# A change to a kernel

A Trainium2 kernel in raw Bass. Each change is traced through the code before it is run; then its result is given, and at the end why.

## The inputs

From the reference program:

~~~python
kernel_name = 'mk_adaln_ffn_d4_seqx_r4_2f38bd'
~~~

The reference program's inputs, by name, type and shape:

~~~text
x: float32 [32, 64, 1024]
cond_128: float32 [32, 128]
fside_S_0: float32 [64]
L0_cond_W0: float32 [128, 128]
L0_cond_b0: float32 [128]
L0_cond_W1: float32 [128, 128]
L0_cond_b1: float32 [128]
L0_cond_W2: float32 [128, 8]
L0_cond_b2: float32 [8]
L0_cond_weight: float32 [8, 64, 64, 1]
L0_cond_bias_k: float32 [8, 64]
L0_ffn_route_w: float32 [8, 1024]
L0_ffn_A: float32 [8, 16, 1024]
L0_ffn_Bw: float32 [8, 1024, 16]
L1_cond_weight: float32 [64, 16, 9]
L1_cond_c_weight: float32 [64, 128]
L1_ffn_weight: float32 [1024, 1024]
L1_ffn_bias: float32 [1024]
L2_cond_weight: float32 [64, 16, 9]
L2_cond_c_weight: float32 [64, 128]
L2_ffn_base_w: float32 [1024, 1024]
L2_ffn_base_b: float32 [1024]
L2_ffn_A: float32 [64, 1024]
L2_ffn_B: float32 [16, 1024, 64]
L2_ffn_router_w: float32 [16, 1024]
L3_cond_W0: float32 [128, 128]
L3_cond_b0: float32 [128]
L3_cond_W1: float32 [128, 128]
L3_cond_b1: float32 [128]
L3_cond_W2: float32 [128, 8]
L3_cond_b2: float32 [8]
L3_cond_weight: float32 [8, 64, 64, 1]
L3_cond_bias_k: float32 [8, 64]
L3_ffn_gate_w: float32 [1024, 8]
L3_ffn_up_w: float32 [1024, 2048]
L3_ffn_down_w: float32 [2048, 1024]
L3_ffn_fc1_w: float32 [1024, 512]
L3_ffn_fc2_w: float32 [512, 1024]
L3_ffn_expert_w: float32 [512, 512]
L3_ffn_ln_gamma: float32 [1024]
L3_ffn_ln_beta: float32 [1024]
~~~

## The kernel

This version passes the check below. Parts that the changes do not touch are left out, as marked.

~~~python
from contextlib import ExitStack
import concourse.bass as bass
from concourse import mybir
F32 = mybir.dt.float32
F32R = mybir.dt.float32r
ALU = mybir.AluOpType
ACT = mybir.ActivationFunctionType
AX = mybir.AxisListType
P = 128
BATCH, CH, D = 32, 64, 1024
NT = BATCH * CH // P
KC = D // P
HALF = D // 2
QC = HALF // P
COND = 128
NK = 8
TAPS, PAD, GROUPS = 9, 4, 4
GI = CH // GROUPS
E0, R0 = 8, 16
# ... lines 20 to 27 left out
PACK = [("cT", BATCH), ("w0_0", P), ("w0_1", P), ("w1_0", P), ("w1_1", P), ("w2_0", NK), ("w2_1", NK), ("b0_0", 1), ("b0_1", 1),
        ("b1_0", 1), ("b1_1", 1), ("cw", 2 * CH)]
KR = BATCH + NK
# ... lines 31 to 50 left out
class Scope:
# ... lines 52 to 57 left out
    def banks(self, name, n):
        return [self.ctx.enter_context(self.nc.psum_tensor(f"{name}{i}", [P, HALF], F32)) for i in range(n)]
# ... lines 60 to 62 left out
    def sems(self, names):
        return [self.semaphore(n) for n in names.split()]
# ... lines 65 to 69 left out
    def clear(self):
        numbers = sorted(sem.num for sem in self.owned)
# ... lines 72 to 93 left out
    both, high, low = tmp[:, 0, 0:2 * n], tmp[:, 1, 0:2 * n], tmp[:, 2, 0:2 * n]
# ... lines 95 to 121 left out
LEAD = 8
SLOTS = LEAD + 1
LAG0 = 5
XS = 4
TURN_AT = {s: LEAD + s - 4 for s in range(4, 4 + NT - LEAD)}
# ... lines 127 to 130 left out
def turning(t):
    return t % 2 if t < LEAD else 0
def first_buffers(nc):
    def at(name, address, shape, dt=F32):
        return place(nc, UPPER, name, address, shape, dt)
    names = {"pack": at("cond_pack", 198592, [P, sum(n for _, n in PACK)]), "rows": at("cond_rows", 201376, [BATCH, 2 * NK + 2 * CH])}
    names["agg"] = at("mix_sums", 128960, [2 * BATCH, CH * CH])
    free = 162336
    for name, shape in (("bk", [KR, P + CH]), ("h0", [P, 2 * BATCH]), ("h1", [P, 2 * BATCH]), ("lg", [BATCH, 2, NK]), ("ex", [BATCH, 2, NK]),
                        ("att", [BATCH, 2, KR]), ("m", [BATCH, 2]), ("z", [BATCH, 2]), ("rz", [BATCH, 2]), ("attT", [KR, 2 * BATCH]),
                        ("ctx12", [BATCH, 2 * CH]), ("bias3", [BATCH, CH]), ("scb", [P, KC]), ("den", [P, KC]), ("quo", [P, KC]),
# ... lines 142 to 150 left out
    names["hp"] = at("h_in", 224096, [P, SLOTS, P + E0])
    names["h"], names["wh"], names["whT"] = at("h_mixed", 190656, [P, P + E0]), at("wh", 191200, [P, P]), at("whT", 191712, [P, P])
    names["small"] = at("l0_small", 192224, [P, 24])
    return names
def phase_first(nc, K, A, SC):
    with ExitStack() as ctx:
        s_ = Scope(nc, ctx)
        buf = first_buffers(nc)
        pack, rows, agg, bk, h0, h1, lg, ex, att, m2, z, rz, attT, ctx12, bias3, scb, den, quo, scb127, tmp, xT, hp, h, wh, whT, small = [
            buf[n] for n in ("pack rows agg bk h0 h1 lg ex att m z rz attT ctx12 bias3 scb den quo scb127 tmp xT hp h wh whT small").split()]
        kern, wa, wb, X, Xs = K["kern"], K["l0_wa"], K["l0_wb"], K["X"] + [buf["X"]], K["Xs"] + [buf["Xs"]]
        x = K["y1T"][:].rearrange("p t k j -> p t (k j)")
        raw = x[:, LEAD:LEAD + KC, :]
        cut, at_ = {}, 0
        for name, n in PACK:
            cut[name] = pack[:, at_:at_ + n]
            at_ += n
# ... lines 168 to 173 stand in the diff
        (pm,) = s_.banks("pmix", 1)
        po = s_.banks("po", 2)
        pv = s_.banks("pv", 2)
        in_mm, mid_mm = (pm, pv[0]), (po[0], po[1])
        (pack_loaded, rows_loaded, kern_loaded, att_zeroed, ident_zeroed, ident_made, ones_made, desc_made, zeroed, edges, ctx_mm, ctx_out,
         mlp, gelus, mlp_step, exps, att_turned, bias_mm, bias0_out, bias3_out, agg_mm, agg_out, suma_mm, suma_out,
         w_step, rounded, turned, taken, scb_turned, scb_out) = s_.sems(
            "pack_loaded rows_loaded kern_loaded att_zeroed ident_zeroed ident_made ones_made desc_made mats_zeroed edges_zeroed ctx_mm "
            "ctx_out mlp_mm gelus mlp_step exps att_turned bias_mm bias0_out bias3_out agg_mm agg_out suma_mm suma_out "
            "w_step w_rounded w_turned w_taken scb_turned scb_out")
# ... lines 184 to 192 stand in the diff
        fc1T = A["fc1T"].rearrange("(l p) h -> p l h", p=P)
        block = s_.block()
        @block.sync
        def _(sp):
# ... lines 197 to 214 stand in the diff
                    sp.wait_ge(x1_made, 2 * (s + 1))
                    sp.dma_start(SC["x1"][s], x[:, s, :]).then_inc(x1_stored[s % 4], 16)
                    for c in SPLIT_AT.get(s, ()):
                        sp.wait_ge(turned, 2 * (c + 1))
                        x_in(LEAD + c)
                t = s if s < AHEAD else s - 1
                if s != AHEAD:
                    sp.wait_ge(x1_stored[t % 4], 16 * (t // 4 + 1))
                    if t >= XS:
                        sp.wait_ge(conv_done, 2 * (t - XS + 1))
                    elif t == XS - 1:
                        sp.wait_ge(h_mm, LEAD)
# ... lines 227 to 229 left out
        def _(pool):
            pool.memset(att[:], 0.0).then_inc(att_zeroed, 1)
            pool.memset(K["ident"][:], 0.0).then_inc(ident_zeroed, 1)
            pool.memset(K["ones"][:], 1.0).then_inc(ones_made, 1)
# ... lines 234 to 239 left out
            pool.wait_ge(ctx_out, 1)
            for i in range(2):
                pool.dma_start(SC["ctx"][i], ctx12[:, i * CH:(i + 1) * CH]).then_inc(stored_ctx, 16)
            pool.wait_ge(bias3_out, 1)
            pool.dma_start(SC["bias3"], bias3[:]).then_inc(stored_bias, 16)
            pool.wait_ge(agg_out, 8)
            for i in range(2):
                pool.dma_start(SC["mats"][i], agg[i * BATCH:(i + 1) * BATCH, :]).then_inc(stored_agg, 16)
            pool.wait_ge(zeroed, 1)
            pool.wait_ge(stored_agg, 32)
            src = SC["mats"][0].rearrange("(t b) (i o) -> b i t o", b=2, i=CH)
            for b in range(2):
                half = slice(b * CH, (b + 1) * CH)
                pool.dma_start(K["mats0"][half, :, half], src[b]).then_inc(mats_loaded, 16)
# ... lines 254 to 256 left out
            pool.wait_ge(h_mm, LEAD + 1)
            pool.dma_start(K["fcA"][:], fc1T[:, :, 0:4 * P]).then_inc(K["fc_loaded"], 16)
            pool.wait_ge(h_mm, LEAD + 3)
            pool.dma_start(K["exp"][:], A["L3_ffn_expert_w"].rearrange("(l p) m -> p l m", p=P)).then_inc(K["fc_loaded"], 16)
            pool.wait_ge(h_mm, NT)
# ... lines 262 to 267 left out
        def _(pe):
            def turn_x(t):
                pe.wait_ge(x_loaded[t % LEAD], 16 * (t // LEAD + 1))
                if t == 0:
                    pe.wait_ge(ident_made, 1)
                if t == LEAD:
                    pe.wait_ge(taken, 2 * KC)
                for i in range(2):
                    if t >= 1:
                        pe.wait_ge(xT_made, 2 * (t - 1) + i + 1)
                    for j in range(4):
                        k = 4 * i + j
                        last = pe.transpose(pt[i][:, j * P:(j + 1) * P], x[:, t, k * P:(k + 1) * P], K["ident"][:])
# ... lines 281 to 289 stand in the diff
                last.then_inc(h_mm, 1)
            def weight(c):
                pe.wait_ge(rounded, c + 1)
                for i in range(2):
                    if c:
                        pe.wait_ge(taken, 2 * (c - 1) + i + 1)
                    else:
                        pe.wait_ge(xT_made, 2 * LEAD)
                    for j in range(4):
                        k = 4 * i + j
                        last = pe.transpose(pt[i][:, j * P:(j + 1) * P], raw[:, c, k * P:(k + 1) * P], K["ident"][:])
                    last.then_inc(turned, 1)
            def turn_scales():
                for c in range(KC):
                    pe.transpose(pv[c // 4][:, (c % 4) * P:(c % 4 + 1) * P], scb127[:, c:c + 1].to_broadcast([P, P]),
                                 K["ident"][:]).then_inc(scb_turned, 1)
            def conv(t, b):
                if b == 0:
                    if t == 0:
                        pe.wait_ge(K["taps_loaded"], 16 * 4)
                        pe.wait_ge(scb_out, 2)
                    pe.wait_ge(X_loaded[t % XS], 16 * KC * (t // XS + 1))
                    pe.wait_ge(Xs_made, 2 * (t + 1))
                if t >= 1:
                    pe.wait_ge(y_made, 2 * (t - 1) + b + 1)
                conv_windows(pe, pv[b][:], K["taps"][0], X[t % XS], Xs[t % XS], b).then_inc(conv_done, 1)
            def early_latent(n):
                if n == 0:
                    pe.wait_ge(K["fc_loaded"], 16 * 4)
                    pe.wait_ge(xT_made, 2 * NT)
                for l in range(NLAT):
                    last = pe.matmul(pt[n][:], K["fcA"][:, l, n * P:(n + 1) * P], K["exp"][:, l, :], start=l == 0, stop=l == NLAT - 1)
                last.then_inc(early_mm, 1)
            pe.wait_ge(pack_loaded, 16)
# ... lines 324 to 365 stand in the diff
                if s < NT:
                    pe.wait_ge(hp_made, s + 1)
                    if s >= 1:
                        pe.wait_ge(route, RS * (s - 1) + 1)
                        pe.wait_ge(whT_made, s)
# ... lines 371 to 376 stand in the diff
                if s in HEAD_AT:
                    head(HEAD_AT[s])
                if s == LAG0 - 2:
                    turn_scales()
                if s in TURN_AT:
                    turn_x(TURN_AT[s])
                for c in SPLIT_AT.get(s, ()):
                    weight(c)
                if 0 <= s - 1 < NT:
# ... lines 386 to 391 stand in the diff
                        pe.matmul(po[i][:], whT[:], wb[:, i * HALF:(i + 1) * HALF], start=True, stop=True).then_inc(o_mm, 1)
                if s < NT:
                    pe.wait_ge(wh_made, s + 1)
                    if s >= 1:
                        pe.wait_ge(whT_made, s)
                    pe.transpose(pm[:, 2 * P:3 * P], wh[:], K["ident"][:]).then_inc(wh_turned, 1)
                if NT <= s < NT + EARLY:
                    early_latent(s - NT)
        @block.scalar
        def _(act):
            def turned_x(t):
                for i in range(2):
                    act.wait_ge(xT_mm, 2 * t + i + 1)
                    if t >= 2 and i == 0:
                        act.wait_ge(h_mm, t if t > LEAD else t - 1)
                    act.copy(xT[turning(t)][:, 4 * i:4 * i + 4, :], pt[i][:].rearrange("k (p o) -> k p o", p=4)).then_inc(xT_made, 1)
            def head_out(t):
                act.wait_ge(h_mm, t + 1)
# ... lines 410 to 444 stand in the diff
                t = s - LAG0 + 1
                if 0 <= t < NT:
                    act.wait_ge(X_loaded[t % XS], 16 * KC * (t // XS + 1))
                    if t >= XS:
                        act.wait_ge(conv_done, 2 * (t - XS + 1))
                    if t == 0:
                        act.wait_ge(edges, 2 * XS)
                    shift_windows(act, Xs[t % XS], X[t % XS], Xs_made)
                if s in TURN_AT:
                    turned_x(TURN_AT[s])
                for c in SPLIT_AT.get(s, ()):
                    for i in range(2):
                        act.wait_ge(turned, 2 * c + i + 1)
                        act.copy(K["cbT"][:, 4 * i:4 * i + 4, c * P:(c + 1) * P],
                                 pt[i][:].rearrange("p (k o) -> p k o", k=4)).then_inc(taken, 1)
                if s < NT:
                    act.wait_ge(wh_turned, s + 1)
                    if s >= 1:
                        act.wait_ge(o_mm, 2 * s)
                    act.copy(whT[:], pm[:, 2 * P:3 * P]).then_inc(whT_made, 1)
                t = {NT - 1: NT - 2, NT + 1: NT - 1}.get(s)
                if t:
                    act.wait_ge(x1_stored[t % 4], 16 * (t // 4 + 1))
                    act.wait_ge(conv_done, 2 * (t - XS + 1))
                    load_windows(act, SC["x1"], t, X[t % XS], X_loaded[t % XS], range(1, KC, 2))
                n = s - NT - 1
                if 0 <= n < EARLY:
                    act.wait_ge(early_mm, n + 1)
                    act.wait_ge(m_mm, NT)
                    act.copy(K["g_out"][:, n, :], pt[n][:]).then_inc(early_out, 1)
# ... lines 475 to 478 left out
        def _(dve):
# ... lines 480 to 490 left out
            def weight_round(c):
                dve.tensor_scalar(raw[:, c, :], raw[:, c, :], quo[:, c:c + 1], ROUND, ALU.mult, ALU.add).then_inc(w_step, 1)
                dve.wait_ge(w_step, W0 + QUOTS + c + 2)
                dve.tensor_scalar(raw[:, c, :], raw[:, c, :], ROUND, None, ALU.subtract).then_inc(rounded, 1)
            def conv_out(t, b):
                dve.wait_ge(conv_done, 2 * t + b + 1)
# ... lines 497 to 499 left out
                dve.tensor_tensor(K["y1T"][:, t, :, b * CH:(b + 1) * CH], pv[b][:].rearrange("k (p c) -> k p c", p=KC),
# ... lines 501 to 508 left out
            dve.tensor_tensor(ctx12[:], pv[1][0:BATCH, 0:2 * CH], fside, ALU.add).then_inc(ctx_out, 1)
            dve.wait_ge(mlp, 6)
            dve.tensor_tensor(lg[:].rearrange("b i k -> b (i k)"), pm[0:BATCH, 0:2 * NK], b2, ALU.add).then_inc(mlp_step, 1)
            dve.wait_ge(mlp_step, 1)
            dve.tensor_reduce(m2[:].unsqueeze(2), lg[:], AX.X, ALU.max).then_inc(mlp_step, 1)
            dve.wait_ge(mlp_step, 2)
            dve.tensor_tensor(lg[:], lg[:], m2[:].unsqueeze(2).to_broadcast([BATCH, 2, NK]), ALU.subtract).then_inc(mlp_step, 1)
            dve.wait_ge(exps, 1)
            dve.tensor_reduce(z[:].unsqueeze(2), ex[:], AX.X, ALU.add).then_inc(mlp_step, 1)
            dve.wait_ge(mlp_step, 4)
            dve.reciprocal(rz[:], z[:]).then_inc(mlp_step, 1)
            dve.wait_ge(mlp_step, 5)
            dve.wait_ge(att_zeroed, 1)
# ... lines 522 to 527 stand in the diff
                dve.tensor_copy(K["bias0"][half, :], pm[half, 0:BATCH].rearrange("o (t b) -> o b t", b=2)[:, b]).then_inc(bias0_out, 1)
            dve.tensor_copy(bias3[:], pm[0:BATCH, 2 * CH:3 * CH]).then_inc(bias3_out, 1)
            edge(Xs[XS - 1])
# ... lines 531 to 540 stand in the diff
                t = s - LAG0
                if t >= 0:
                    conv_out(t, 0)
                if s < NT:
                    at = RS * s
                    dve.wait_ge(m_mm, s + 1)
                    dve.scalar_tensor_tensor(out=h[:], in0=K["sumA"][:], scalar=K["bias0"][:, s:s + 1], in1=pm[:, 0:P + E0],
                                             op0=ALU.mult, op1=ALU.add).then_inc(route, 1)
                    dve.wait_ge(route, at + 1)
                    logits = h[:, P:P + E0]
                    dve.tensor_reduce(m, logits, AX.X, ALU.max).then_inc(route, 1)
                    dve.wait_ge(route, at + 2)
                    dve.scalar_tensor_tensor(out=key, in0=logits, scalar=m, in1=K["desc"][:, E2 - E0:E2], op0=ALU.is_ge,
                                             op1=ALU.mult).then_inc(route, 1)
                    dve.wait_ge(route, at + 3)
                    dve.tensor_reduce(kmax, key, AX.X, ALU.max).then_inc(route, 1)
                    dve.wait_ge(route, at + 4)
                    dve.tensor_scalar(gain, key, kmax, m, ALU.is_equal, ALU.mult).then_inc(route, 1)
                    dve.wait_ge(route, at + 5)
                    if s >= 1:
                        dve.wait_ge(wh_turned, s)
                    dve.tensor_tensor(wh[:].rearrange("p (e r) -> p e r", e=E0), h[:, 0:P].rearrange("p (e r) -> p e r", e=E0),
                                      gain.unsqueeze(2).to_broadcast([P, E0, R0]), ALU.mult).then_inc(wh_made, 1)
                    dve.wait_ge(wh_made, s + 1)
                    dve.sem_inc(route, 1)
                if t >= 0:
                    conv_out(t, 1)
                    dve.wait_ge(y_made, 2 * (t + 1))
                    dve.tensor_reduce(K["top"][:, t, :].unsqueeze(2), K["y1T"][:, t, :, :], AX.X, ALU.max,
                                      apply_absolute_value=True).then_inc(topped, 1)
                if s == LAG0 - 1:
                    dve.wait_ge(scb_turned, KC)
                    for i in range(2):
                        dve.tensor_copy(K["scb_row"][:, i * HALF:(i + 1) * HALF], pv[i][:]).then_inc(scb_out, 1)
                if 0 <= s - 1 < NT:
                    slot = x[:, s - 1, :]
                    for i in range(2):
# ... lines 578 to 583 stand in the diff
    rows = out.rearrange("k (p c) -> k p c", p=KC)
    for g in range(GROUPS):
        cols = rows[:, :, g * GI:(g + 1) * GI]
        pe.matmul(cols, x[:, b * GROUPS + g, :], taps[0][:, g, :], start=True, stop=False)
        last = pe.matmul(cols, xs[:, b * GROUPS + g, :], taps[1][:, g, :], start=False, stop=True)
    return last
def load_windows(sp, dram, t, dst, sem, parts=range(KC)):
    view = dram.rearrange("t (n c) (p k) -> t p c n k", n=2 * GROUPS, p=KC)
    for p in parts:
        sp.dma_start(dst[p * GI:(p + 1) * GI, :, :], view[t, p]).then_inc(sem, 16)
def shift_windows(act, xs, x, sem):
    act.copy(xs[0:CH, :, 0:P - 1], x[0:CH, :, 1:P]).then_inc(sem, 1)
    act.copy(xs[CH:P, :, 1:P], x[CH:P, :, 0:P - 1]).then_inc(sem, 1)
# ... lines 597 to 611 left out
def l0_buffers(s_):
# ... lines 613 to 617 left out
    names["l0_wb"] = s_.sb("l0_wb", [P, D])
    names["taps0"] = [s_.sb(f"taps0{i}", [P, GROUPS, P]) for i in range(2)]
    names["bias0"], names["sumA"] = s_.sb("bias0", [P, NT]), s_.sb("sumA", [P, P + E0])
    s_.sb("l0_locals", [P, SMALL - NT - P - E0 + 4 * D + D])
    names["l0_wa"] = s_.sb("l0_wa", [P, KC, P + E0])
# ... lines 623 to 632 left out
def l1_buffers(s_):
# ... lines 634 to 646 left out
    names["pf"], names["pv"] = s_.banks("pf", 2), s_.banks("pw", 2)
    return names
def phase_l1(nc, K, A, SC, s_, buf, ahead):
    y, X, Xs = K["y1T"], K["X"], K["Xs"]
    base_hi, base_lo = K["l2_base"]
    x1, x2, bias, y2, stage, mag, peak, row, tmp, pf, pv, pt, pb, pg = [buf[n] for n in (
        "x1 x2 bias y2 stage mag peak row tmp pf pv pt pb pg").split()]
# ... lines 654 to 658 left out
    (bias_loaded, base_loaded, kept, mag_made, peaked, turned, quoted, spread, scaled, rounded, z_hi, z_lo, f_mm, xb, x2_part, x2_made,
     Xs_made, conv_done, y2_made, base_rounded, base_rest, g_mm, g_out) = s_.sems(
# ... lines 661 to 672 left out
    def shift_tile(act, t):
        act.wait_ge(X_loaded[t % 3], 16 * KC * (t // 3 + 1))
        if t >= 3:
            act.wait_ge(conv_done, 2 * (t - 2))
        shift_windows(act, Xs[t % 3], X[t % 3], Xs_made)
    def conv_half(pe, t, b):
        if b == 0:
            pe.wait_ge(X_loaded[t % 3], 16 * KC * (t // 3 + 1))
            pe.wait_ge(Xs_made, 2 * (t + 1))
        if t >= 1:
            pe.wait_ge(y2_made, 2 * (t - 1) + b + 1)
        conv_windows(pe, pv[b][:], K["taps"][1], X[t % 3], Xs[t % 3], b).then_inc(conv_done, 1)
# ... lines 685 to 687 left out
    def conv_out_half(dve, t, b):
        dve.wait_ge(conv_done, 2 * t + b + 1)
# ... lines 690 to 693 left out
        dve.tensor_tensor(y2[:, t % 2, :, b * CH:(b + 1) * CH], pv[b][:].rearrange("k (p c) -> k p c", p=KC),
# ... lines 695 to 698 left out
    def sync(sp):
        sp.dma_start(bias[:], A["L1_ffn_bias"].partition_broadcast(P)).then_inc(bias_loaded, 16)
# ... lines 701 to 706 left out
        def windows_in(t):
            sp.wait_ge(x2_stored[t % 2], 16 * (t // 2 + 1))
            if t >= 3:
                sp.wait_ge(conv_done, 2 * (t - 2))
            load_windows(sp, SC["x2"], t, X[t % 3], X_loaded[t % 3])
        for s in range(NT):
# ... lines 713 to 715 left out
            if 0 <= t < KC:
                if t:
                    sp.wait_ge(base_rest, t)
                sp.dma_start(stage[:], A["l2_base"][:, t, :]).then_inc(base_loaded, 16)
# ... lines 720 to 729 left out
    def gpsimd(pool):
        ahead["tables"](pool)
# ... lines 732 to 745 left out
    def scalar(act):
        def high(t):
# ... lines 748 to 750 left out
            act.copy(z[t][0][:], y[:, t, :, :]).then_inc(z_hi, 1)
# ... lines 752 to 759 left out
        def latent_out(n):
            act.wait_ge(g_mm, n + 1 - EARLY)
            act.wait_ge(g_stored[n % 2], 16 * (n // 2))
            act.copy(gout[:, n % 2, :], pg[n % 2][:]).then_inc(g_out, 1)
# ... lines 764 to 780 left out
        for s in range(2, NT):
# ... lines 782 to 801 left out
            if 0 <= k < KC:
                act.wait_ge(base_loaded, 16 * (k + 1))
                act.wait_ge(z_lo, k + 1)
                act.copy(base_hi[:, k, :], stage[:]).then_inc(base_rounded, 1)
# ... lines 806 to 814 left out
    def vector(dve):
# ... lines 816 to 859 left out
        def scaled_out(t, h):
            half = slice(h * HALF, (h + 1) * HALF)
# ... lines 862 to 869 left out
        def residual(t, h):
            half = slice(h * HALF, (h + 1) * HALF)
# ... lines 872 to 948 left out
    def tensor(pe):
# ... lines 950 to 965 left out
        def product(t, h):
            if t >= 1:
                pe.wait_ge(x2_part, 2 * (t - 1) + h + 1)
            for k in range(KC):
                last = split_product(pe, pf[h][:], [v[:, k, :] for v in z[t]],
                                     [K["cbT"][:, k, h * HALF:(h + 1) * HALF]], k == 0, k == KC - 1)
# ... lines 972 to 1029 left out
    return dict(sync=sync, gpsimd=gpsimd, scalar=scalar, vector=vector, tensor=tensor, conv=conv, conv_out=conv_out,
                shift_tile=shift_tile, store_y2=store_y2, turned=turned, peaked=peaked, scaled=scaled, conv_done=conv_done,
                y2_made=y2_made, y2_stored=y2_stored, x2_stored=x2_stored, x2_made=x2_made, x2_part=x2_part, base_rest=base_rest, f_mm=f_mm, y2=y2)
def l2_buffers(nc, s_):
# ... lines 1034 to 1072 left out
    names["rT"] = [both(f"pair_rT{i}", (LAST, TABLES)[i], [P, HALF], 4 * HALF) for i in range(2)]
# ... lines 1074 to 1080 left out
    names["ea"], names["tr"], names["po"] = s_.banks("l2_ea", 2), s_.banks("l2_tr", 2), s_.banks("l2_po", 4)
# ... lines 1082 to 1095 left out
def l3_buffers(nc, s_):
# ... lines 1097 to 1103 left out
    names["x3b"], names["act_f"] = at("l3_x3b", slot(0), [P, 2, D]), at("hidden", slot(5), [P, 2, HALF])
# ... lines 1105 to 1114 left out
    names["pu"] = s_.ctx.enter_context(nc.psum_tensor("pu", [P, 4 * HALF], F32))
    names["pd"] = [s_.banks(f"pd{v}_", 2) for v in range(2)]
    return names
def phase_l2(nc, K, A, SC, s_, buf, first, prior):
    B, B_raw, y2s, y2, war, blank, lg, below, every, pos, expert_of, ids, G, Gd, res, brow, brow_raw, bias_tmp, val, taken, pick = [buf[n] for n in (
        "B B_raw y2s y2 war blank lg below every pos expert_of ids G Gd res brow brow_raw bias_tmp val taken pick").split()]
    half_tmp, rT, eo, x3, d, mats, bias3, y3, y3h, y, y_raw, ea, tr, po = [buf[n] for n in (
        "half_tmp rT eo x3 d mats bias3 y3 y3h y y_raw ea tr po").split()]
# ... lines 1123 to 1129 left out
    po = [po[0:2], po[2:4]]
    out_banks = [ea, po[1]]
    py = [ea, tr]
# ... lines 1133 to 1137 left out
    (war_loaded, tables_step, blank_stored, r_mm, routed_out, y2_hi, y2_lo, base_mm, x3p_made, bias_zeroed, bias_loaded, bias_hi, bias_lo,
     ones_cut, gate_hi, gate_lo, ids_made, route, exps, rank_mm, val_stored, B_top, B_half, B_rest) = s_.sems(
        "l2_war_loaded route_tables blank_stored router_mm router_out y2_hi y2_lo base_mm x3_base l2_bias_zeroed l2_bias_loaded l2_bias_hi "
        "l2_bias_lo ones_cut gate_hi gate_lo pair_ids route_step exp_done rank_mm pairs_stored l2_B_top l2_B_half l2_B_rest")
    (row_ids, twice, tr_mm, r_hi, r_lo, eo_mm, eo_act, eo_dve, mats_zeroed, d_first, x3_made, y_mm, y3_made, y3_hi, y3_lo) = s_.sems(
        "row_ids pair_twice pair_turned rT_hi rT_lo expert_mm expert_out_act expert_out_dve mats3_zeroed delta_first x3_made y3_mm y3_made "
        "y3_hi y3_lo")
    def chunk(c):
        return slice(c * HALF, (c + 1) * HALF)
    def rows_of(g):
        return min(4, NEXP - 4 * g)
    def load_war(act):
        act.dma_start(war[:], A["l2_war"]).then_inc(war_loaded, 16)
# ... lines 1151 to 1153 left out
    def first_y2_high(act):
        for c in range(2):
            act.wait_ge(y_loaded[c], 16)
            act.copy(y2s[0][:, chunk(c)], y2[:, chunk(c)]).then_inc(y2_hi, 1)
# ... lines 1158 to 1180 left out
    def router_out(act, t):
# ... lines 1182 to 1186 left out
        act.copy(lg[:, t, :], ea[t % 2][:, R2:R2 + E2]).then_inc(routed_out, 1)
        act.copy(res[:, t, :], ea[t % 2][:, 0:R2]).then_inc(routed_out, 1)
    def all_expert_rows(eng):
        for b, sem in enumerate(eo_stored):
            eng.wait_ge(sem, 16 * len(range(b, NEXP, 4)))
# ... lines 1192 to 1195 left out
    def sync(sp):
# ... lines 1197 to 1209 left out
        def B_in(q):
            sp.dma_start(B_raw[:, 2 * q:2 * q + 2, :], A["l2_B"][:, 2 * q:2 * q + 2, :]).then_inc(B_loaded[q // 2], 16)
# ... lines 1212 to 1224 left out
        sp.wait_ge(prior["conv_done"], 2 * (NT - 2))
        for row in (brow_raw[0:1, :], brow_raw[BR - 1:BR, :], bias_tmp[BR - 1:BR, :]):
            sp.dma_start(row, A["L2_ffn_base_b"].partition_broadcast(1)).then_inc(bias_loaded, 16)
# ... lines 1228 to 1243 left out
        sp.wait_ge(prior["conv_done"], 2 * (NT - 1))
# ... lines 1245 to 1299 left out
    def gpsimd(pool):
        pool.wait_ge(prior["base_rest"], KC)
        pool.memset(brow_raw[:], 0.0).then_inc(bias_zeroed, 1)
        pool.wait_ge(prior["conv_done"], 2 * NT)
# ... lines 1304 to 1336 left out
    def scalar(act):
        def y2_high(t, c):
            act.wait_ge(y_loaded[c], 16 * (t + 1))
            act.wait_ge(base_mm, 2 * (t - 1) + c + 1)
            act.copy(y2s[0][:, chunk(c)], y2[:, chunk(c)]).then_inc(y2_hi, 1)
        def B_split(e):
# ... lines 1343 to 1348 left out
            act.copy(half_tmp[R2:P, :], B_raw[R2:P, e, :]).then_inc(B_half, 1)
            act.copy(B[0:R2, e, :], B_raw[0:R2, e, :]).then_inc(B_top, 1)
        def pair_rows_twice(g):
# ... lines 1352 to 1355 left out
            act.copy(Gd[:, g % 2, 0:n, :, :], G[:, g % 3, 0:n, 0:R2].unsqueeze(2).to_broadcast([P, n, 2, R2])).then_inc(twice, 1)
        def r_high(g):
# ... lines 1358 to 1361 left out
            act.copy(rT[g % 2][0][:, 0:n], tr[g % 2][:, 0:n]).then_inc(r_hi, 1)
        def expert_out(i):
# ... lines 1364 to 1366 left out
            act.copy(eo[i % 4][:, 0:HALF], out_banks[i % 2][0][:]).then_inc(eo_act, 1)
# ... lines 1368 to 1375 left out
        act.wait_ge(K["l2_loaded"], 16)
        act.copy(K["gate_s"][:, :, 0, :], K["gate"][:]).then_inc(gate_hi, 1)
        act.copy(K["ones_r"][:], K["ones"][:]).then_inc(ones_cut, 1)
# ... lines 1379 to 1382 left out
        act.copy(brow[:], brow_raw[:]).then_inc(bias_hi, 1)
# ... lines 1384 to 1389 left out
        act.activation(ex[:], ex[:], ACT.Exp).then_inc(exps, 1)
        act.wait_ge(route, 11)
        act.activation(e2[:], e2[:], ACT.Exp).then_inc(exps, 1)
# ... lines 1393 to 1416 left out
        for s in range(9):
# ... lines 1418 to 1420 left out
            for t in mixed_tiles(s):
                act.wait_ge(y3_made, 2 * (t + 1))
                if t < NT // 2:
# ... lines 1424 to 1427 left out
                    act.copy(y[0][:, :, cols], y_raw[:, :, cols]).then_inc(y3_hi, 1)
                else:
                    if NT // 2 + 2 <= t < NT - 2:
                        act.wait_ge(y3_stored[t % 2], 32 * ((t - NT // 2) // 2))
                    act.copy(y3h[y3_slot(t)][:], y3[y3_slot(t)][:]).then_inc(y3_hi, 1)
# ... lines 1433 to 1440 left out
    def vector(dve):
# ... lines 1442 to 1444 left out
        def base_out(t):
# ... lines 1446 to 1449 left out
            for h in range(2):
                dve.tensor_tensor(x3[t][:, chunk(h)], po[t % 2][h][:], x3[t][:, chunk(h)], ALU.add).then_inc(x3p_made, 1)
# ... lines 1452 to 1454 left out
        def spread(small):
            return small.unsqueeze(2).to_broadcast([P, NT, E2])
# ... lines 1457 to 1549 left out
        def expert_out(i):
# ... lines 1551 to 1553 left out
            dve.tensor_copy(eo[i % 4][:, HALF:D], out_banks[i % 2][1][:]).then_inc(eo_dve, 1)
# ... lines 1555 to 1642 left out
    def tensor(pe):
        def base_part(t, k, h):
            return split_product(pe, po[t % 2][h][:], [v[:, k * P:(k + 1) * P] for v in y2s],
# ... lines 1646 to 1659 left out
        def base_bias(t):
# ... lines 1661 to 1663 left out
            for h in range(2):
                last = pe.matmul(po[t % 2][h][:], K["ones_r"][0:BR, :], brow[:, chunk(h)], start=False, stop=True)
# ... lines 1666 to 1692 left out
        def expert_tile(i):
# ... lines 1694 to 1700 left out
            for h in range(2):
                for part in range(2):
                    last = pe.matmul(out_banks[i % 2][h][:], rT[g % 2][part][:, n * P:(n + 1) * P],
                                     B[:].rearrange("p e o -> p (e o)")[:, bass.ds(at + h * HALF, HALF)], start=part == 0, stop=part == 1)
# ... lines 1705 to 1756 left out
    return dict(sync=sync, gpsimd=gpsimd, scalar=scalar, vector=vector, tensor=tensor, y_ready=y_ready, y3_stored=y3_stored,
                x3b_stored=x3b_stored, x3p_made=x3p_made, y3_made=y3_made,
                ahead=dict(war=load_war, y2_load=load_first_y2, y2_high=first_y2_high, y2_low=first_y2_low, tables=make_tables,
# ... lines 1760 to 1765 left out
def phase_l3(nc, K, A, SC, out, s_, buf, prior):
    HT = NT // 2
    TOK = HT * P
    NB = TOK // HALF
# ... lines 1770 to 1776 left out
    pu = [pu_all[:, q * HALF:(q + 1) * HALF] for q in range(2 * NB)]
# ... lines 1778 to 1780 left out
    up_hi, up_lo, dn_hi, dn_lo, up_mm, relu, squared, h_hi, h_lo, dn_mm, added = s_.sems(
        "up_hi up_lo down_hi down_lo up_mm relu squared hid_hi hid_lo down_mm added")
    g_mm, gT_made, g_turned, g_out, topped, g_summed = s_.sems(
        "gate_mm gateT_made gate_turned gate_out gate_topped gate_summed")
    gamma_loaded, eps_set, centred, ssq_made, rooted, inverted, weighed, out_made = s_.sems(
# ... lines 1786 to 1788 left out
    def first_raw(sp, i):
        sp.dma_start(raw[i][:], tile_of(A["up"], i)).then_inc(up_loaded[i], 16)
    def mixed_stored(eng):
        for sem in x3b_stored:
            eng.wait_ge(sem, 16 * NT // 4)
        for sem in y3_stored:
            eng.wait_ge(sem, 32 * NT // 4)
    def first_up_hi(act, i):
        act.wait_ge(up_loaded[i], 16)
        act.copy(up[i][0][:], raw[i][:]).then_inc(up_hi, 1)
# ... lines 1799 to 1820 left out
    def sync(sp):
        for stored in K["g_stored"]:
            sp.wait_ge(stored, 16 * KC // 2)
        def pair(g, j, u, lat, asked=False):
            ups, downs, c = (SC["g2"], A["fc2"], 2 * j - NINT) if lat else (A["up"], A["down"], 2 * j)
# ... lines 1826 to 1831 left out
        for half in range(2):
            for r in range(2):
                pair(NPAIR * half + r, r, r, False, asked=half == 0 and r == 0)
            if half == 0:
                sp.wait_ge(y3_stored[1], 32 * NT // 4)
                sp.dma_start(gamma[:], A["L3_ffn_ln_gamma"].partition_broadcast(P)).then_inc(gamma_loaded, 16)
# ... lines 1838 to 1842 left out
    def gpsimd(pool):
        def load_y(g):
            for sem in y3_stored:
                pool.wait_ge(sem, 32 * NT // 4)
            for n in range(NB):
                pool.wait_ge(up_mm, Q * (g + 1) - NB + 1 + n)
                for part in range(2):
                    cols = slice(n * HALF, (n + 1) * HALF)
                    pool.dma_start(y[part][:, :, cols], SC["y3"][part][:, :, cols]).then_inc(y_loaded[n], 16)
        def add_beta(half):
            for sem in x3b_stored:
                pool.wait_ge(sem, 16 * NT // 4)
            for T in range(HT * half, HT * (half + 1)):
                pool.dma_start(tile_of(SC["x3b"], T), A["L3_ffn_ln_beta"].partition_broadcast(P), accum_op=ALU.add).then_inc(beta_added[half], 16)
        def body(g, u, use, half, front, back, lat=False, lat_back=False, first=False, end=False):
# ... lines 1858 to 1872 left out
    def scalar(act):
        def up_part(g, i):
            act.wait_ge(up_loaded[i], 16 * (g + 1))
            act.wait_ge(up_mm, Q * g + (ORDER.index(NB * i + NB - 1 if i else 1) + 1 if isinstance(g, int) and g == 1 else NB * (i + 1)))
            act.copy(up[i][0][:], raw[i][:]).then_inc(up_hi, 1)
        def dn_part(u, use, i):
            act.wait_ge(dn_loaded[u][i], 16 * use)
            act.copy(dn[u][i][0][:], raw[i][:]).then_inc(dn_hi, 1)
# ... lines 1881 to 1896 left out
        def body(g, u, use, half, front, back, lat=False, lat_back=False, first=False, end=False):
# ... lines 1898 to 1910 left out
            def turn_gate(n):
# ... lines 1912 to 1914 left out
                act.copy(gT[:, n * HALF:(n + 1) * HALF], pd[n][0][0:2 * EG, :]).then_inc(gT_made, 1)
# ... lines 1916 to 1918 left out
            for k, q in enumerate(ORDER if opening else range(Q)):
                i, cols = q // NB, slice((q % NB) * HALF, (q % NB + 1) * HALF)
# ... lines 1921 to 1925 left out
                if lat:
                    act.copy(hid[u][0][:, i, cols], pu[q]).then_inc(h_hi, 1)
                else:
# ... lines 1929 to 1934 left out
                    act.copy(hid[u][0][:, i, cols], act_f[:, k % 2, :]).then_inc(h_hi, 1)
# ... lines 1936 to 1944 left out
    def vector(dve):
# ... lines 1946 to 1949 left out
        def add(g, t, half, lat_back, first, end):
            dve.wait_ge(dn_mm, HT * g + 2 * (t + 1) if end else HT * (g + 1) + t + 1)
            T = HT * half + t
            for h in range(2):
                part, bank = acc[:, t, h * HALF:(h + 1) * HALF], pd[t % 2][h][:]
# ... lines 1955 to 1991 left out
        def body(g, u, use, half, front, back, lat=False, lat_back=False, first=False, end=False):
# ... lines 1993 to 2010 left out
            for k, q in enumerate(ORDER if opening else range(Q)):
                if front:
                    i, cols = q // NB, slice((q % NB) * HALF, (q % NB + 1) * HALF)
# ... lines 2014 to 2026 left out
    def tensor(pe):
# ... lines 2028 to 2032 left out
        def upward(g, q, half):
# ... lines 2034 to 2037 left out
            for k in range(KC):
                last = split_product(pe, pu[q], [w[:, k * P:(k + 1) * P] for w in up[i]],
                                     [v[:, k, n * HALF:(n + 1) * HALF] for v in y], k == 0, k == KC - 1)
            last.then_inc(up_mm, 1)
        def downward(g, u, t):
# ... lines 2043 to 2047 left out
            for h in range(2):
                for i in range(2):
                    last = split_product(pe, pd[t % 2][h][:], [w[:, i, t * P:(t + 1) * P] for w in hid[v]],
                                         [w[:, h * HALF:(h + 1) * HALF] for w in dn[v][i]], i == 0, i == 1)
            last.then_inc(dn_mm, 1)
        def downward_both(g, t):
# ... lines 2054 to 2060 left out
            for h in range(2):
                for n in range(4):
                    v, i = n // 2, n % 2
                    last = split_product(pe, pd[t % 2][h][:], [w[:, i, t * P:(t + 1) * P] for w in hid[v]],
                                         [w[:, h * HALF:(h + 1) * HALF] for w in dn[v][i]], n == 0, n == 3)
            last.then_inc(dn_mm, 2)
        def body(g, u, use, half, front, back, lat=False, lat_back=False, first=False, end=False):
# ... lines 2068 to 2070 left out
            def gate_block(n):
                y_there(pe, n, half)
                for k in range(KC):
                    cols = slice(n * HALF, (n + 1) * HALF)
# ... lines 2075 to 2118 left out
def build(nc, A, out):
    SC = {}
    for name, shape in (("bias3", (BATCH, CH)), ("g", (NLAT, P, KC, P)), ("x1", (NT, P, D)), ("x2", (NT, P, D)),
                        ("y2T", (NT, P, D)), ("x3b", (NT, P, D))):
        SC[name] = nc.dram_tensor("scratch_" + name, shape, F32).ap()
    SC["ctx"] = [nc.dram_tensor(f"scratch_ctx{i}", (BATCH, CH), F32).ap() for i in range(2)]
    SC["mats"] = [nc.dram_tensor(f"scratch_mats{i}", (BATCH, CH * CH), F32).ap() for i in range(2)]
    SC["y3"] = [nc.dram_tensor(f"scratch_y3_{part}", (P, KC, NT // 2 * P), F32).ap() for part in ("hi", "lo")]
    SC["pairs"] = nc.dram_tensor("scratch_pairs", ((NEXP + 1) * P, RW), F32).ap()
    SC["eo"] = nc.dram_tensor("scratch_expert_out", (PAIRS, D), F32).ap()
    SC["g2"] = SC["g"].rearrange("c p k j -> c p (k j)")
    with ExitStack() as ctx:
        s = Scope(nc, ctx)
        K = dict(ident=s.sb("ident", [P, P]))
        with ExitStack() as shared:
            K["ones"] = Scope(nc, shared).sb("ones", [P, P])
        K["ones_r"], K["desc"], K["gate"] = s.sb("ones_r", [P, P], F32R), s.sb("desc", [P, E2]), s.sb("gate", [P, KC, EG])
        K["gate_s"] = s.sb("gate_pair", [P, KC, 2, EG], F32R)
        with ExitStack() as shared:
# ... lines 2138 to 2144 stand in the diff
        K["setup_stored"] = s.sems("ctx_stored bias3_stored agg_stored setup_kept mats0_loaded")
        with ExitStack() as shared:
            K["kern"] = Scope(nc, shared).sb("mix_kernels", [KR, CH * CH])
        with ExitStack() as shared:
            K.update(persistent_buffers(Scope(nc, shared)))
        with ExitStack() as shared:
            K.update(l0_buffers(Scope(nc, shared)))
# ... lines 2152 to 2158 stand in the diff
        z_one = [place(nc, UPPER, f"z_one_{part}", 194496 + 4 * D * i, [P, KC, P], F32R) for i, part in enumerate(("hi", "lo"))]
        with ExitStack() as both:
            s23 = Scope(nc, both)
            with ExitStack() as shared:
                buf1 = l1_buffers(Scope(nc, shared)) | {"z_one": z_one}
            with ExitStack() as shared:
                buf2 = l2_buffers(nc, Scope(nc, shared))
            buf3 = l3_buffers(nc, s23) | low3
            K["y"], K["y_raw"] = buf2["y"], buf2["y_raw"]
            first, prior = {}, {}
            two = phase_l2(nc, K, A, SC, s23, buf2, first, prior)
            three = phase_l3(nc, K, A, SC, out, s23, buf3, two)
            first.update(three["first"])
            prior.update(phase_l1(nc, K, A, SC, s23, buf1, two["ahead"]))
# ... lines 2173 to 2201 left out
def lay_out(i):
# ... lines 2203 to 2221 left out
    a["cond_rows"] = c(np.tile(np.concatenate([b2, fside])[None, :], (BATCH, 1)))
    bk = [np.asarray(i[f"L{L}_cond_bias_k"]) for L in "03"]
    kern = [np.asarray(i[f"L{L}_cond_weight"])[..., 0].transpose(0, 2, 1).reshape(NK, CH * CH) for L in "03"]
    a["bias_k"] = np.zeros((KR, P + CH), np.float32)
    a["bias_k"][0:NK, 0:P] = np.concatenate([bk[0], bk[0]], axis=1)
    a["bias_k"][BATCH:KR, P:] = bk[1]
    a["mix_kernels"] = np.zeros((KR, CH * CH), np.float32)
    a["mix_kernels"][0:NK], a["mix_kernels"][BATCH:KR] = kern
# ... lines 2230 to 2241 left out
    wa = np.concatenate([np.asarray(i["L0_ffn_A"]).reshape(E0 * R0, D), np.asarray(i["L0_ffn_route_w"])])
    a["l0_wa"] = chunks(feat(wa).T)
    a["l0_wb"] = c(feat(np.asarray(i["L0_ffn_Bw"]).transpose(0, 2, 1))).reshape(P, D)
# ... lines 2245 to 2256 left out
def kernel(**inputs):
# ... lines 2258 to 2268 left out
    return np.asarray(result).reshape(BATCH, CH, KC, P).transpose(0, 1, 3, 2).reshape(BATCH, CH, D)
~~~

## The check

Each version is built for the chip and then run in the instruction-level simulator with its race detector on. The run must end, and the outputs must be finite and agree with the reference within bounds. A version can fail by a data race, a semaphore race, a deadlock, NaN or inf, wrong values, a read of memory that it has not written, or a refusal by the build. The simulator fills memory that was never written with NaN and refuses most reads of bytes that still belong to an earlier tile.

## Change 1, to the kernel above

~~~diff
--- before.py
+++ after.py
@@ -168,6 +168,7 @@
         b2, fside = rows[:, 0:2 * NK], rows[:, 2 * NK:2 * NK + 2 * CH]
         bk0, bk3 = bk[:, 0:P], bk[:, P:P + CH]
         m, kmax = small[:, 0:1], small[:, 1:2]
+        tables = small[:, 2:4]
         key, gain = small[:, 8:16], small[:, 16:24]
         pt = s_.banks("pt", 2)
         (ph,) = s_.banks("ph", 1)
@@ -184,9 +185,9 @@
         stored_ctx, stored_bias, stored_agg, kept, mats_loaded = K["setup_stored"]
         w_loaded, x_loaded = s_.slot_sems("w_loaded", 4), s_.slot_sems("x_loaded", LEAD)
         x1_stored, X_loaded = s_.slot_sems("x1_stored", 4), s_.slot_sems("X_loaded", XS)
-        (xT_mm, xT_made, h_mm, hp_made, m_mm, route, wh_made, wh_turned, whT_made, o_mm, x1_made, Xs_made, conv_done,
+        (xT_mm, xT_made, h_mm, hp_made, m_mm, tabled, route, wh_made, wh_turned, whT_made, o_mm, x1_made, Xs_made, conv_done,
          y_made, topped, early_mm, early_out) = s_.sems(
-            "xT_mm xT_made h_mm hp_made m_mm route_step wh_made wh_turned whT_made o_mm x1_made Xs_made conv_done "
+            "xT_mm xT_made h_mm hp_made m_mm tabled route_step wh_made wh_turned whT_made o_mm x1_made Xs_made conv_done "
             "y1_made y1_topped early_mm early_out")
         RS = 6
         W0 = KC + 1
@@ -197,18 +198,17 @@
             def x_in(t):
                 sp.dma_start(x[:, t, :], A["x"][t]).then_inc(x_loaded[t % LEAD], 16)
             sp.dma_start(pack[:], A["cond_pack"]).then_inc(pack_loaded, 16)
+            x_in(0)
             sp.dma_start(rows[:], A["cond_rows"]).then_inc(rows_loaded, 16)
-            x_in(0)
+            x_in(1)
             sp.dma_start(bk[:], A["bias_k"]).then_inc(kern_loaded, 16)
             sp.dma_start(kern[:], A["mix_kernels"]).then_inc(kern_loaded, 16)
-            for t in range(1, 4):
+            for t in range(2, LEAD):
                 x_in(t)
             for c in range(4):
                 sp.dma_start(raw[:, 2 * c:2 * c + 2, :],
                              A["L1_ffn_weight"][2 * c * P:2 * (c + 1) * P, :].rearrange("(c p) d -> p c d", p=P)).then_inc(w_loaded[c], 16)
-            for t in range(4, LEAD):
-                x_in(t)
-            for dst, src, sem in K["kept_loads"][2:]:
+            for dst, src, sem in K["kept_loads"][1:]:
                 sp.dma_start(dst, src).then_inc(sem, 16)
             for s in range(NT + 1):
                 if s < NT:
@@ -281,9 +281,7 @@
                     last.then_inc(xT_mm, 1)
             def head(t):
                 pe.wait_ge(xT_made, 2 * (t + 1))
-                if t == 0:
-                    pe.wait_ge(K["l0_loaded"], 32)
-                else:
+                if t:
                     pe.wait_ge(hp_made, t)
                 for k in range(KC):
                     last = pe.matmul(ph[:, 0:P + E0], xT[turning(t)][:, k, :], wa[:, k, :], start=k == 0, stop=k == KC - 1)
@@ -324,42 +322,43 @@
             for i in range(2):
                 pe.matmul(in_mm[i][:, 0:BATCH], cut[f"w0_{i}"], cut["cT"], start=True, stop=True).then_inc(mlp, 1)
             pe.matmul(pv[1][0:BATCH, 0:2 * CH], cut["cT"], cut["cw"], start=True, stop=True).then_inc(ctx_mm, 1)
-            turn_x(0)
             for i in range(2):
                 pe.wait_ge(gelus, i + 1)
                 pe.matmul(mid_mm[i][:, 0:BATCH], cut[f"w1_{i}"], h0[:, i * BATCH:(i + 1) * BATCH],
                           start=True, stop=True).then_inc(mlp, 1)
-            head(0)
+            turn_x(0)
             for i in range(2):
                 pe.wait_ge(gelus, 2 + i + 1)
                 pe.matmul(pm[0:BATCH, i * NK:(i + 1) * NK], h1[:, i * BATCH:(i + 1) * BATCH],
                           cut[f"w2_{i}"], start=True, stop=True).then_inc(mlp, 1)
-            turn_x(1)
-            head(1)
-            turn_x(2)
+            pe.wait_ge(ones_made, 1)
+            pe.wait_ge(K["wa_loaded"], 16)
+            pe.wait_ge(ctx_out, 1)
+            for k in range(KC):
+                last = pe.matmul(pv[1][:, 2 * P:3 * P + E0], K["ones"][:], wa[:, k, :], start=k == 0, stop=k == KC - 1)
+            last.then_inc(suma_mm, 1)
             pe.wait_ge(mlp_step, 7)
             for i in range(2):
                 pe.transpose(pv[0][0:KR, i * BATCH:(i + 1) * BATCH], att[:, i, :], K["ident"][0:BATCH, 0:BATCH]).then_inc(mlp, 1)
-            head(2)
+            turn_x(1)
             pe.wait_ge(att_turned, 1)
             pe.wait_ge(kern_loaded, 32)
             pe.matmul(pm[:, 0:BATCH], bk0, attT[:, 0:BATCH], start=True, stop=True).then_inc(bias_mm, 1)
             pe.matmul(pm[0:BATCH, 2 * CH:3 * CH], attT[:, BATCH:], bk3, start=True, stop=True).then_inc(bias_mm, 1)
-            turn_x(3)
-            for c in range(8):
-                if c >= 2:
-                    pe.wait_ge(agg_out, c - 1)
-                pe.matmul(po[c % 2][0:2 * BATCH, :], attT[:], kern[:, c * HALF:(c + 1) * HALF], start=True, stop=True).then_inc(agg_mm, 1)
-            for t in range(3, LEAD):
-                if t + 1 < LEAD:
-                    turn_x(t + 1)
+            for n in range(4):
+                for c in (2 * n, 2 * n + 1):
+                    if c >= 2:
+                        pe.wait_ge(agg_out, c - 1)
+                    pe.matmul(po[c % 2][0:2 * BATCH, :], attT[:], kern[:, c * HALF:(c + 1) * HALF], start=True,
+                              stop=True).then_inc(agg_mm, 1)
+                if n % 2 == 0:
+                    head(n // 2)
+                else:
+                    turn_x(2 + n // 2)
+            for t in range(2, LEAD):
                 head(t)
-            pe.wait_ge(ones_made, 1)
-            pe.wait_ge(bias0_out, 2)
-            pe.wait_ge(bias3_out, 1)
-            for k in range(KC):
-                last = pe.matmul(pm[:, 0:P + E0], K["ones"][:], wa[:, k, :], start=k == 0, stop=k == KC - 1)
-            last.then_inc(suma_mm, 1)
+                if t + 2 < LEAD:
+                    turn_x(t + 2)
             for s in range(NT + LAG0):
                 if s >= LAG0:
                     conv(s - LAG0, 0)
@@ -371,6 +370,8 @@
                     else:
                         pe.wait_ge(mats_loaded, 32)
                         pe.wait_ge(suma_out, 1)
+                        pe.wait_ge(bias0_out, 2)
+                        pe.wait_ge(bias3_out, 1)
                     pe.matmul(pm[:, 0:P + E0], K["mats0"][:, s, :], hp[:, s % SLOTS, :], start=True, stop=True).then_inc(m_mm, 1)
                 if s >= LAG0:
                     conv(s - LAG0, 1)
@@ -386,6 +387,7 @@
                     pe.wait_ge(whT_made, s)
                     if s == 1:
                         pe.wait_ge(agg_out, 8)
+                        pe.wait_ge(K["wb_loaded"], 16)
                     for i in range(2):
                         if s >= 2:
                             pe.wait_ge(x1_made, 2 * (s - 2) + i + 1)
@@ -410,35 +412,38 @@
                 if t >= SLOTS:
                     act.wait_ge(m_mm, t - SLOTS + 1)
                 act.copy(hp[:, t % SLOTS, :], ph[:, 0:P + E0]).then_inc(hp_made, 1)
-            for dst, src, sem in K["kept_loads"][:2]:
+            for dst, src, sem in K["kept_loads"][:1]:
                 act.dma_start(dst, src).then_inc(sem, 16)
+            act.wait_ge(ones_made, 1)
+            act.activation(tables[:, 0:1], K["ones"][:, 0:1], ACT.Gelu).then_inc(tabled, 1)
             act.wait_ge(pack_loaded, 16)
             for i in range(2):
                 act.wait_ge(mlp, i + 1)
                 act.activation(h0[:, i * BATCH:(i + 1) * BATCH], in_mm[i][:, 0:BATCH], ACT.Gelu,
                                bias=cut[f"b0_{i}"]).then_inc(gelus, 1)
-            turned_x(0)
             for i in range(2):
                 act.wait_ge(mlp, 2 + i + 1)
                 act.activation(h1[:, i * BATCH:(i + 1) * BATCH], mid_mm[i][:, 0:BATCH], ACT.Gelu,
                                bias=cut[f"b1_{i}"]).then_inc(gelus, 1)
-            head_out(0)
+            act.activation(tables[:, 1:2], K["ones"][:, 0:1], ACT.Exp).then_inc(tabled, 1)
+            turned_x(0)
             act.wait_ge(mlp_step, 3)
             act.activation(ex[:], lg[:], ACT.Exp).then_inc(exps, 1)
-            turned_x(1)
-            head_out(1)
-            turned_x(2)
             act.wait_ge(mlp, 8)
             act.copy(attT[:], pv[0][0:KR, 0:2 * BATCH]).then_inc(att_turned, 1)
-            head_out(2)
-            turned_x(3)
-            for c in range(8):
-                act.wait_ge(agg_mm, c + 1)
-                act.copy(agg[:, c * HALF:(c + 1) * HALF], po[c % 2][0:2 * BATCH, :]).then_inc(agg_out, 1)
-            for t in range(3, LEAD):
-                if t + 1 < LEAD:
-                    turned_x(t + 1)
+            turned_x(1)
+            for n in range(4):
+                for c in (2 * n, 2 * n + 1):
+                    act.wait_ge(agg_mm, c + 1)
+                    act.copy(agg[:, c * HALF:(c + 1) * HALF], po[c % 2][0:2 * BATCH, :]).then_inc(agg_out, 1)
+                if n % 2 == 0:
+                    head_out(n // 2)
+                else:
+                    turned_x(2 + n // 2)
+            for t in range(2, LEAD):
                 head_out(t)
+                if t + 2 < LEAD:
+                    turned_x(t + 2)
             for s in range(NT + LAG0 - 1):
                 if s in HEAD_AT:
                     head_out(HEAD_AT[s])
@@ -522,6 +527,8 @@
             for i in range(2):
                 dve.tensor_tensor(att[:, i, i * BATCH:i * BATCH + NK], ex[:, i, :], rz[:, i:i + 1].to_broadcast([BATCH, NK]),
                                   ALU.mult).then_inc(mlp_step, 1)
+            dve.wait_ge(suma_mm, 1)
+            dve.tensor_copy(K["sumA"][:], pv[1][:, 2 * P:3 * P + E0]).then_inc(suma_out, 1)
             dve.wait_ge(bias_mm, 2)
             for b in range(2):
                 half = slice(b * CH, (b + 1) * CH)
@@ -531,10 +538,8 @@
             for c in range(KC):
                 weight_top(c)
             weight_scales()
-            for c in range(KC):
+            for c in range(KC - 2):
                 weight_round(c)
-            dve.wait_ge(suma_mm, 1)
-            dve.tensor_copy(K["sumA"][:], pm[:, 0:P + E0]).then_inc(suma_out, 1)
             dve.wait_ge(desc_made, E2)
             dve.wait_ge(suma_out, 1)
             for s in range(NT + LAG0):
@@ -578,6 +583,8 @@
                         dve.wait_ge(o_mm, 2 * (s - 1) + i + 1)
                         half = slice(i * HALF, (i + 1) * HALF)
                         dve.tensor_tensor(slot[:, half], po[i][:], slot[:, half], ALU.add).then_inc(x1_made, 1)
+                if s < 2:
+                    weight_round(KC - 2 + s)
             dve.wait_ge(topped, NT)
             dve.wait_ge(scb_out, 2)
 def conv_windows(pe, out, taps, x, xs, b):
@@ -2138,7 +2145,7 @@
             K["y1T"] = Scope(nc, shared).sb("y1T", [P, NT, KC, P])
         low3 = l3_low_buffers(nc)
         K["l2_base"] = s.split("l2_base", [P, KC, D])
-        K["taps_loaded"], K["l0_loaded"], K["l2_loaded"] = s.sems("taps_loaded l0_weights_loaded l2_weights_loaded")
+        K["taps_loaded"], K["wa_loaded"], K["wb_loaded"], K["l2_loaded"] = s.sems("taps_loaded l0_wa_loaded l0_wb_loaded l2_weights_loaded")
         K["x3b_loaded"] = s.slot_sems("x3b_loaded")
         K["g_stored"] = s.slot_sems("g_stored")
         K["out_stored"], K["fc_loaded"] = s.sems("out_stored fc_loaded")
@@ -2152,7 +2159,7 @@
         with ExitStack() as shared:
             K.update(latent_buffers(Scope(nc, shared)))
         K["taps"], K["ctx"] = [K["taps0"], K["taps1"]], [K["ctx1"], K["ctx2"]]
-        K["kept_loads"] = [(K["l0_wa"][:], A["l0_wa"], K["l0_loaded"]), (K["l0_wb"][:], A["l0_wb"], K["l0_loaded"])]
+        K["kept_loads"] = [(K["l0_wa"][:], A["l0_wa"], K["wa_loaded"]), (K["l0_wb"][:], A["l0_wb"], K["wb_loaded"])]
         K["kept_loads"] += [(K["taps"][c][i][:], A["taps"][c, i], K["taps_loaded"]) for c in range(2) for i in range(2)]
         K["kept_loads"] += [(K["gate"][:], A["gate"], K["l2_loaded"])]
         phase_first(nc, K, A, SC)
~~~

### Trace

**Step 1, the hunks.**
- `tables = small[:, 2:4]`: two more columns of `small` get a name.
- The semaphore list gains `tabled`, in the same place in both lists.
- SP: `x_in(0)` and `x_in(1)` move forward, `x_in(2..7)` go before the four weight loads, and `kept_loads[1:]` now includes `l0_wb`.
- `head(0)` loses its `l0_loaded` wait.
- PE prologue: `turn_x`, `head` and the aggregate matmuls are interleaved anew. The `sumA` product moves from `pm` to `pv[1][:, 256:392]`.
- PE loop: at s=0, `bias0_out` and `bias3_out` waits are added; at s=1, `wb_loaded`.
- ACT: one kept load, two warming activations, and the order to match PE.
- DVE: the `sumA` copy goes before the bias copies. `weight_round(6)` and `(7)` move into steps 0 and 1.
- `build`: `l0_loaded` becomes `wa_loaded` and `wb_loaded`.

**Step 2, `tables`.** `small` is [P, 24] at 192224. Columns 0 and 1 are `m` and `kmax`; 8 to 23 are `key` and `gain`. Columns 2 and 3 are bytes 192232 to 192239, inside the tensor and used by no other printed name. The input is `K["ones"][:, 0:1]`, filled by the pool memset, and ACT waits `ones_made` 1 first. Gelu and Exp from SBUF to SBUF fp32 are legal ACTIVATEs. Nothing waits on `tabled`, so it can block nothing. The results are never read.

**Step 3, loads.** Each `x_in(t)` for t<8 has its own semaphore `x_loaded[t]` and slot t; weights fill slots 8 to 15, so swapping them touches no common bytes. `wa_loaded` reaches 16 from one DMA. PE waits 16 on it before the `sumA` product, and `head(0)` comes later on the same PE queue, so its missing wait is covered. `wb_loaded` reaches 16 once; its first reader is the `po` matmul at s=1, which now waits for it. `taps_loaded` still gets 64. The slices [:1] and [1:] cover every kept load once.

**Step 4, PSUM of the moved product.** Does `pv[1]` have a user on either side? Before it: the `ctx12` matmul, read by DVE, closed by `pe.wait_ge(ctx_out, 1)`. After it: `turn_scales` at s=3, whose c=4..7 write `pv[1]`. PE waited `suma_out` 1 at s=0, so DVE's copy is finished. Columns 256 to 391 lie in one 2 KiB bank. k=0 starts the group, and the earlier group in the bank is closed, so the clearing of bits that the Trainium skill's PSUM page describes harms nothing. Between them the `att` transposes use `pv[0]`, another bank.

**Step 5, `pm` and `po`.** `pm` carries the first input product, then logits, then biases. The bias matmuls follow PE's `mlp_step` 7 wait, after DVE's logit read. The old tail waited for both bias reads before reusing `pm`; now the s=0 hunk has `bias0_out` 2 and `bias3_out` 1 just before the first mix matmul. This also gives DVE its order for `bias0`, through `m_mm`. `po` held `mid_mm`, read before `gelus` 4, which PE waited for. For c=2, `agg_out` 1 frees `po[0]`; for c=7, `agg_out` 6 frees `po[1]`. Step 1 of the loop waits `agg_out` 8.

**Step 6, prologue for deadlock.** PE runs mid, `turn_x(0)`, logits, sum, `att` turn, `turn_x(1)`, biases. ACT runs gelus, the Exp warmer, `turned_x(0)`, then waits `mlp_step` 3. DVE gets `mlp` 6 without needing the sum, and issues `mlp_step` 6 and 7 before its new `suma_mm` wait. PE issues `suma_mm` before waiting `mlp_step` 7. Its `ctx_out` wait precedes DVE's `mlp` 6 wait in DVE order, so no ring forms. ACT waits `mlp` 8, copies `attT`, then does `turned_x(1)`; PE's `turn_x(1)` follows those transposes and needs `xT_made` 1 and 2, already made.

**Step 7, heads and turns by hand.** n=0: agg 0, 1, head 0. n=1: agg 2, 3, turn 2. n=2: agg 4, 5, head 1. n=3: agg 6, 7, turn 3. Then head 2, turn 4, head 3, turn 5, up to head 5, turn 7, head 6, head 7. ACT has the same list. `turned_x(2)` waits `h_mm` 1 before refilling `xT[0]`, which head 0 read; `turned_x(3)` waits 2, and head 1 precedes turn 3. `turned_x(7)` waits 6, and head 5 has been issued. `head(1)` waits `hp_made` 1 from `head_out(0)` at n=0. `turn_x(2)` waits `xT_made` 3 and 4, from `turned_x(1)`. All eight turns and heads occur once.

**Step 8, does the earlier `sumA` write hit live bytes?** `kern` shares the allocator region with `l0_buffers` through released scopes, and `kern` is now still to be read when `sumA` is written. In the passing order, `bias0` was already written while aggregate matmuls could read `kern`, with no wait between them and a race detector on. `bias0` is therefore outside `kern`. `sumA` is allocated right after `bias0`, while the scopes suggest `kern` starts at or below it, so `sumA` is above too. The old `sumA` copy likewise had no order against the store of `agg`. Against `bk` at 162336, the `l0_locals` reserve is sized with `bias0` and `sumA` subtracted, which suggests the placed locals start after them; the exact addresses are left out.

**Step 9, the deferred rounds.** `weight_round(6)` waits `w_step` W0+QUOTS+8, met by its own increment after rounds 0 to 5; round 7 follows in order, so the counts are unchanged. `raw[:, 6]` and `[:, 7]` are slots 14 and 15, far from slots 0 and 1 touched by x1 at these steps. Could PE need `rounded` 8 before DVE ends step 1? DVE step 1 needs `o_mm` 1 and 2 from PE step 1, after `weight(c)` in that step. So 7 must not be split at PE step 0 or 1, nor 6 at step 0 before `wh` work that DVE step 0 needs. DVE step 0 needs only `m_mm` 1, issued earlier, so c=6 is safe from any step. The map `SPLIT_AT` is left out. `turn_x(8)` at s=4 waits `taken` 16 and comes before that step's splits, so all eight fall within s=0..3; an even spread puts 6 and 7 at s=3. At s=3 DVE's step 1 needs nothing from PE beyond step 1, so it finishes.

**Step 10, `quo` lives longer.** Its last read moves to DVE step 1. `fcA` is loaded at `h_mm` 9, after head 8, after `taken` 16, hence after round 7. Other placements are not printed, and no printed write meets it.

**Step 11, weighing.** No printed line gives a fault. The riskiest new access is the `sumA` product in `pv[1]`, closed by `pe.wait_ge(ctx_out, 1)` before and `pe.wait_ge(suma_out, 1)` after. What remains is the unseen `SPLIT_AT` (a deadlock if 7 came at step 0 or 1) and the exact addresses of the shared region. A pass is expected.

Verdict before the run: it passes the check (chance of passing: 83 in 100).

### Result

The version passed the check. It also gave the right result on a Trainium2 chip.

## Why change 1 passed

A near version failed with a data race:

~~~text
PsumBankConflict: PSUM bank conflict (core 0): PE WRITE(pv1) and the earlier DVE READ(pv1) both use PSUM bank 7, partitions 0-31, and nothing orders them: the earlier instruction is DVE instruction #7 and engine PE is only synchronized with DVE instructions through #0.
Prior Instruction I-1646 : DVE TensorTensor wait:S[ctx_mm]>=1 out=[dt.float32@set_ctx12_set:[[128, 32], [1, 128]]] in=[dt.float32@pv1_set:[[512, 32], [1, 128]], dt.float32@cond_rows_set+16:[[144, 32], [1, 128]]] op=AluOpType.add  update:S[ctx_out]++1
[cut]
~~~

From that version to this one:

~~~diff
--- before.py
+++ after.py
@@ -334,4 +334,5 @@
             pe.wait_ge(ones_made, 1)
             pe.wait_ge(K["wa_loaded"], 16)
+            pe.wait_ge(ctx_out, 1)
             for k in range(KC):
                 last = pe.matmul(pv[1][:, 2 * P:3 * P + E0], K["ones"][:], wa[:, k, :], start=k == 0, stop=k == KC - 1)
@@ -566,6 +567,4 @@
                     dve.tensor_tensor(wh[:].rearrange("p (e r) -> p e r", e=E0), h[:, 0:P].rearrange("p (e r) -> p e r", e=E0),
                                       gain.unsqueeze(2).to_broadcast([P, E0, R0]), ALU.mult).then_inc(wh_made, 1)
-                if s < 2:
-                    weight_round(KC - 2 + s)
                     dve.wait_ge(wh_made, s + 1)
                     dve.sem_inc(route, 1)
@@ -585,4 +584,6 @@
                         half = slice(i * HALF, (i + 1) * HALF)
                         dve.tensor_tensor(slot[:, half], po[i][:], slot[:, half], ALU.add).then_inc(x1_made, 1)
+                if s < 2:
+                    weight_round(KC - 2 + s)
             dve.wait_ge(topped, NT)
             dve.wait_ge(scb_out, 2)
~~~

The fragile place is the `sumA` product, moved from `pm` into `pv[1][:, 2 * P:3 * P + E0]`. That bank still serves DVE, which reads partitions 0 to 31, columns 0 to 127, to make `ctx12`. The columns are disjoint, but the Trainium skill's PSUM page says that two engines collide on the same bank and 32-partition quadrant, whatever the columns.

PE's printed waits before the product are on `pack_loaded`, `gelus`, `x_loaded`, `ident_made`, `ones_made` and `wa_loaded`; `turn_x(0)` skips the `xT_made` wait. None of them orders DVE's read, and the `mlp_step` 7 wait comes only after the product. `pe.wait_ge(ctx_out, 1)` supplies the order, because `ctx_out` is raised by that very read.

The near version lacked this line. The message names a PE write of `pv1` against I-1646, the DVE `TensorTensor` that updates `ctx_out`, both in bank 7, partitions 0-31, with PE synchronized with DVE only through #0.

On the other side, DVE reads the product and raises `suma_out`. PE waits for it at s=0, before `turn_scales` writes `pv[1]` at s=3. The old wait for the bias reads of `pm` moved to s=0 as `bias0_out` 2 and `bias3_out` 1, just before the first mix product.

The trace in hindsight. The forecast was right. Step 4 decided it: it closed the new bank use with `ctx_out` before and `suma_out` after, and step 5 kept the `pm` waits.

Two clauses in step 9 are false. The x1 sums touch no slot at DVE step 0 and only slot 0 at step 1, not "slots 0 and 1", which leaves the conclusion unchanged. The other is "nor 6 at step 0". DVE step 0 needs only `m_mm` 1 and PE issues that before `weight(6)`, so round 6 is reached; the same step says later that c=6 is safe.

Step 8 rested on left-out addresses of `kern`, `sumA` and the locals, and step 9 on the left-out `SPLIT_AT` with a guessed spread. The pass settles in the simulator that round 7 does not deadlock and that the earlier `sumA` write races with nothing; the correct chip result agrees.

To carry over. When a product is moved into another PSUM bank to run earlier, find the last read of that bank and quadrant by any other engine, disjoint columns included, and the wait that orders it on the writing engine.
